# A change to a kernel

A Trainium2 kernel in raw Bass. Each change is traced through the code before it is run; then its result is given, and at the end why.

## The inputs

From the reference program:

~~~python
kernel_name = 'mk_cond_seq_d4_seqx_r8_5e3d57'
~~~

The reference program's inputs, by name, type and shape:

~~~text
x: float32 [32, 32, 128]
itok_B_0_15: int32 [32]
itok_B_0_7: int32 [32]
itok_B_0_2: int32 [32]
condB_theta: float32 [32]
condB_phi: float32 [32]
L0_cond_down_W: float32 [32, 128]
L0_cond_down_b: float32 [32]
L0_cond_up_W: float32 [128, 32]
L0_cond_up_b: float32 [128]
L0_cond_expert_W: float32 [16, 32, 32]
L0_cond_expert_b: float32 [16, 32]
L0_cond_domain_emb: float32 [16, 32]
L0_cond_ln_gamma: float32 [128]
L0_cond_ln_beta: float32 [128]
L1_cond_Wi: float32 [8, 128, 512]
L1_cond_bi: float32 [8, 512]
L1_cond_Wo: float32 [8, 512, 128]
L1_cond_bo: float32 [8, 128]
L1_cond_gamma: float32 [8, 128]
L1_cond_beta: float32 [8, 128]
L2_cond_w1_nr: float32 [128, 128]
L2_cond_b1_nr: float32 [128]
L2_cond_w2_nr: float32 [128, 128]
L2_cond_b2_nr: float32 [128]
L2_cond_w1_tsr: float32 [128, 128]
L2_cond_b1_tsr: float32 [128]
L2_cond_w2_tsr: float32 [128, 128]
L2_cond_b2_tsr: float32 [128]
L2_cond_w1_sr: float32 [128, 256]
L2_cond_b1_sr: float32 [256]
L2_cond_w2_sr: float32 [256, 128]
L2_cond_b2_sr: float32 [128]
L2_cond_w3_sr: float32 [128, 128]
L2_cond_b3_sr: float32 [128]
L2_cond_gamma: float32 [128]
L2_cond_beta: float32 [128]
~~~

## The kernel

This version passes the check below. Parts that the changes do not touch are left out, as marked.

~~~python
import concourse.bass as bass
from concourse import mybir
from contextlib import ExitStack
fp32 = mybir.dt.float32
i32 = mybir.dt.int32
ACT = mybir.ActivationFunctionType
ALU = mybir.AluOpType
AX = mybir.AxisListType
ENG = mybir.EngineType
P = 128
B, S, D = 32, 32, 128
NT = B * S // P
BT = P // S
HALF = NT // 2
HC = HALF * P
HB = B // 2
A, E0 = 32, 16
E1, I1 = 8, 512
NC1 = I1 // P
NW = (B + (BT - 1) * E1) // BT
PAD = B * S
WARM_UP = 9
LAG = 3
NXS = 3
WROW = 8
HALF_PI = 1.5707963267948966
EPS0, EPS1, EPS2 = 1e-5, 1e-12, 1e-5
R_BI, R_BO, R_G1, R_BE1, R_G0, R_BE0, R_NR, R_TSR, R_SR, R_SR2, R_LAST = 0, 32, 40, 48, 56, 57, 58, 59, 60, 62, 63
NR = 66
L2_BANK = {(0, 0): 2, (0, 1): 3, (0, 2): 4, (0, 3): 5, (1, 0): 6, (1, 1): 7, (0, 4): 0,
           (1, 2): 1, (1, 3): 2, (1, 4): 4}
LAST_BANK = (3, 5, 6, 7)
L0_BANK = (0, 2, 1, 3)
L2_ORDER = [(0, 0), (0, 1), (0, 2), (0, 3), (1, 0), (1, 1), (0, 4), (1, 2), (1, 3), (1, 4)]
def conditional_layers(nc, x, idx_domain, idx_expert, idx_cond, theta, phi,
# ... lines 36 to 40 left out
    with ctx:
        def sb(name, shape, dt=fp32):
            return ctx.enter_context(nc.sbuf_tensor(name, shape, dt))
        def sem(name):
            return ctx.enter_context(nc.semaphore(name))
        x_tok = sb("x_tok", [P, NT, D])
        xT = sb("xT", [P, NT * P])
        x1T = sb("x1T", [P, PAD + BT * S])
        x2T = sb("x2T", [P, PAD + BT * S])
        x2rT = sb("x2rT", [P, NT * P])
        ident = sb("ident", [P, P])
        vec_rows = sb("vec_rows", [NR, P])
        vecT = sb("vecT", [P, NR])
# ... lines 54 to 61 left out
        dom = sb("dom", [B, 4])
        dom_idx = sb("dom_idx", [B, 1], i32)
        wg = sb("wg", [B, A, A])
        wgT = sb("wgT", [A, A, B])
        eb_rows = sb("eb_rows", [B, A])
        emb_rows = sb("emb_rows", [B, A])
        bsum = sb("bsum", [B, A])
        bsumT = sb("bsumT", [A, B])
        exp_i = sb("exp_i", [B, B], i32)
        exp_f = sb("exp_f", [B, B])
        expcol_i = sb("expcol_i", [B, 1], i32)
        keys = sb("keys", [B, B])
        keycol = sb("keycol", [B, 2])
        before = sb("before", [B, B])
        ones = sb("ones", [B, B])
        iota_r = sb("iota_r", [B, B])
        iota_p = sb("iota_p", [B, 1])
        pad_col = sb("pad_col", [B, BT])
        col_less_pad = sb("col_less_pad", [B, BT, B])
        tri = sb("tri", [B, E1, E1])
        c_lt = sb("c_lt", [B, E1 + 1, B])
        s_cum = sb("s_cum", [B, E1 + 1])
        n_e = sb("n_e", [B, E1])
        c_nw = sb("c_nw", [B, E1, E1])
        nw_e = sb("nw_e", [B, E1])
        c_tri = sb("c_tri", [B, E1, E1])
        cw = sb("cw", [B, E1])
        cwx = sb("cwx", [B, E1])
        base = sb("base", [B, E1])
        c_w = sb("c_w", [B, E1])
        c_s = sb("c_s", [B, E1])
        wv = sb("wv", [B, 6])
        places = sb("places", [B, BT])
        c_slot = sb("c_slot", [B, BT, B])
        slot = sb("slot", [B, BT])
        win_p = sb("win_p", [B, WROW], i32)
        win = sb("win", [1, NW * WROW], i32)
        bat_i = sb("bat_i", [P, B], i32)
        bat = sb("bat", [P, 3, B])
        quad = sb("quad", [P, BT])
        ang_q = sb("ang_q", [P, 2 * NT, BT])
        ang_t = sb("ang_t", [P, 2, NT])
        ang = sb("ang", [P, 8, NT])
        trig = sb("trig", [P, 8, NT])
        last_b = sb("last_b", [P, B])
        c_last = sb("c_last", [P, 2, B])
        warm = sb("warm", [1, 1])
        mhalf = sb("mhalf", [P, HALF])
        stats = sb("stats", [P, 2, HALF, 6])
        mv = sb("mv", [P, 2, HALF, 2])
        vpe = sb("vpe", [P, 2, HALF])
        rstd = sb("rstd", [P, 2, HALF])
        z0 = sb("z0", [P, NT, D])
# ... lines 115 to 129 left out
        g2r = sb("g2r", [P, D])
        be2r = sb("be2r", [P, D])
        u2 = sb("u2", [P, NT, D])
        z2 = sb("z2", [P, NT, D])
# ... lines 134 to 136 left out
        bank = [ctx.enter_context(nc.psum_tensor(f"bank{i}", [P, 512], fp32)) for i in range(8)]
        ld_dom, ld_exp, ld_bat, ld_cond = sem("ld_dom"), sem("ld_exp"), sem("ld_bat"), sem("ld_cond")
        ld_x = [sem(f"ld_x{i}") for i in range(2)]
        ld_vec, ld_du, ld_dcol, ld_upb = sem("ld_vec"), sem("ld_du"), sem("ld_dcol"), sem("ld_upb")
# ... lines 141 to 145 left out
        ident_ready, consts = sem("ident_ready"), sem("consts")
        idx_ready, before_ready, rank_psum, win_ready = (
            sem("idx_ready"), sem("before_ready"), sem("rank_psum"), sem("win_ready"))
        angles_ready, trig_ready = sem("angles_ready"), sem("trig_ready")
        small_psum, small_ready = sem("small_psum"), sem("small_ready")
# ... lines 151 to 153 left out
        o0_psum, mv_ready, rstd_ready = sem("o0_psum"), sem("mv_ready"), sem("rstd_ready")
        z0_ready, z0T_psum, x1_ready = sem("z0_ready"), sem("z0T_psum"), sem("x1_ready")
# ... lines 156 to 163 left out
        dstep = sem("dstep")
        pstep = sem("pstep")
        block = ctx.enter_context(nc.Block())
        def row(v):
            return v.rearrange("(a b) -> a b", a=1)
        def col(v):
            return v.rearrange("(a b) -> a b", b=1)
        def everywhere(v, parts):
            return row(v).to_broadcast([parts, v.shape[0]])
        def tiles(b):
            return bank[b].rearrange("p (k c) -> p k c", c=P)
        def tile0(t):
            return tiles(L0_BANK[t // 2])[:, t % 2, :]
        def up_chunk(w, c):
            return bank[2 + 2 * (w % 2) + c // 2][:, (c % 2) * P:(c % 2 + 1) * P]
        def win_values(engine, w, first, n, top):
            return nc.values_load_multi_w_load_instructions(
                win[0:1, w * WROW + first:w * WROW + first + n], engines=[engine], min_val=0, max_val=top,
                skip_runtime_bounds_check_because="computed on chip as sums of one-hot picks, within the range")[1]
        def window_columns(engine, w):
            return win_values(engine, w, 0, BT, PAD + (BT - 1) * S)
        def window_expert(engine, w):
            return win_values(engine, w, BT, 1, E1 - 1)[0]
        def fours(v, t):
            return v.rearrange("p t (q f) -> p t q f", f=4)[:, t, :, :]
        def trig4(k, t):
            return trig[:, None, k:k + 4, t].to_broadcast([P, D // 4, 4])
        def pairs(v, t):
            return v.rearrange("p t (q a f) -> p t q a f", a=2, f=2)[:, t, :, :, :]
        def trig2(f, t):
            return trig[:, None, 4 + f:8:2, t].to_broadcast([P, D // 4, 2])
# ... lines 195 to 212 left out
            def load_wo(h):
                es = slice(h * E1 // 2, (h + 1) * E1 // 2)
                sp.dma_start(wo[:, es, :, :], Wo[es].rearrange("e (c i) h -> i e c h", i=P)).then_inc(ld_wo, 16)
            def load_wi(w):
                e = window_expert(ENG.SP, w)
                if w >= 3:
                    sp.wait_ge(up_done, 2 * (w - 2))
                sp.dma_start(wi_st[:, w % 3, :],
                             Wi.rearrange("e h i -> (e h) i")[bass.ds(e * P, P), :]).then_inc(ld_wi[w % 3], 16)
# ... lines 222 to 243 left out
        def _(pe):
            T = nc.tensor
# ... lines 246 to 248 left out
            for h in range(2):
# ... lines 250 to 253 left out
                if h == 0:
                    pe.wait_ge(ld_du, 32)
                    T.transpose(bank[6][:, 0:A], down_rows[:, :], ident[0:A, 0:A])
                    T.transpose(bank[6][0:A, P:2 * P], up_rows[:, :], ident[:, :]).then_inc(small_psum, 1)
            pe.wait_ge(small_ready, 1)
            for h in range(2):
                pe.wait_ge(xT_ready, h + 1)
                T.matmul(bank[2 + h][0:A, :], downT[:, :], xT[:, h * HC:(h + 1) * HC],
                         start=True, stop=True).then_inc(hid_psum, 1)
            pe.wait_ge(before_ready, 1)
            T.matmul(bank[7][0:B, 0:B], ones[:, :], before[:, :], start=True, stop=True).then_inc(rank_psum, 1)
            pe.wait_ge(wgT_ready, 1)
            for h in range(2):
                pe.wait_ge(hid_ready, h + 1)
                for k in range(HB):
                    b = h * HB + k
# ... lines 270 to 276 left out
            for h in range(2):
                pe.wait_ge(hid2_ready, h + 1)
                for k in range(HALF):
# ... lines 280 to 283 left out
                    if k % 2:
                        last.then_inc(o0_psum, 1)
            for h in range(2):
                pe.wait_ge(z0_ready, h + 1)
                for k in range(HALF):
                    last = T.transpose(bank[4 + h][:, k * P:(k + 1) * P], z0[:, h * HALF + k, :], ident[:, :])
                last.then_inc(z0T_psum, 1)
            def up(w):
                pe.wait_ge(ld_wi[w % 3], 16 * (w // 3 + 1))
                pe.wait_ge(xs_ready, w + 1)
                if w >= 2:
                    pe.wait_ge(gelu_done, 2 * (w - 1))
                for c in range(NC1):
                    last = T.matmul(up_chunk(w, c), wi_st[:, w % 3, c * P:(c + 1) * P],
                                    xs[:, w % NXS, :], start=True, stop=True)
                    if c % 2:
                        last.then_inc(up_done, 1)
            def down(w, e):
                pe.wait_ge(xr_ready, w + 1)
                if w >= 2:
                    pe.wait_ge(z1_ready, w - 1)
                o = bank[6 + w % 2][:, 0:D]
                T.matmul(o, xrT[:, w % 2, :], ident[:, :], start=True, stop=False)
                for c in range(NC1):
                    pe.wait_ge(gelu_done, 2 * w + c // 2 + 1)
                    last = T.matmul(o, hT[:, w % 2, c * P:(c + 1) * P], wo[:, bass.ds(e, 1), c, :],
                                    start=False, stop=(c == NC1 - 1))
                last.then_inc(down_done, 1)
            def backT(w):
                pe.wait_ge(z1_ready, w + 1)
                if w >= 2:
                    pe.wait_ge(x2_done, w - 1)
                T.transpose(bank[w % 2][:, 0:P], z1[:, w % LAG, :], ident[:, :]).then_inc(z1T_done, 1)
# ... lines 317 to 330 left out
            def first_layer(h, k):
                T.matmul(bank[L2_BANK[h, k]][:, :], w1[:, k, :], x2T[:, h * HC:(h + 1) * HC],
                         start=True, stop=True).then_inc(l2_psum, 1)
            def second_layer(h):
                b = bank[L2_BANK[h, 4]][:, :]
                T.matmul(b, w2s[:, 0, :], h2[:, h, 2, :], start=True, stop=False)
                T.matmul(b, w2s[:, 1, :], h2[:, h, 3, :], start=False, stop=True).then_inc(l2_psum, 1)
# ... lines 338 to 361 left out
        def _(act):
            V = nc.scalar
            act.dma_start(down_rows[:, :], down_W).then_inc(ld_du, 16)
            act.dma_start(up_rows[:, :], up_W).then_inc(ld_du, 16)
            act.dma_start(down_col[:, :], col(down_b)).then_inc(ld_dcol, 16)
            act.dma_start(upT[A:A + 1, :], row(up_b)).then_inc(ld_upb, 16)
            act.wait_ge(consts, 1)
            V.activation(warm[:, :], quad[0:1, 0:1], ACT.Sin)
            for h in range(2):
                act.wait_ge(xT_psum, h + 1)
                V.copy(xT[:, h * HC:(h + 1) * HC], bank[h][:, :]).then_inc(xT_ready, 1)
                if h == 0:
                    act.wait_ge(small_psum, 1)
                    V.copy(downT[:, :], bank[6][:, 0:A]).then_inc(small_ready, 1)
            V.copy(upT[0:A, :], bank[6][0:A, P:2 * P]).then_inc(small_ready, 1)
            act.wait_ge(angles_ready, 1)
            V.activation(trig[:, :, :], ang[:, :, :], ACT.Sin).then_inc(trig_ready, 1)
            act.wait_ge(ld_dcol, 16)
            for h in range(2):
                act.wait_ge(hid_psum, h + 1)
                V.activation(hid[:, h * HC:(h + 1) * HC], bank[2 + h][0:A, :], ACT.Gelu,
                             bias=down_col[:, 0:1]).then_inc(hid_ready, 1)
            act.wait_ge(small_psum, 2)
            V.copy(vecT[:, :], bank[6][:, 2 * P:2 * P + NR]).then_inc(small_ready, 1)
            act.wait_ge(small_ready, 3)
            act.wait_ge(z0T_psum, 1)
            V.activation(x1T[:, 0:HC], bank[4][:, :], ACT.Identity, bias=vecT[:, R_BE0:R_BE0 + 1],
                         scale=vecT[:, R_G0:R_G0 + 1]).then_inc(x1_ready, 1)
            act.wait_ge(ld_win, 16)
            for w in range(NW + LAG):
                v = w - LAG
# ... lines 393 to 419 left out
        def _(dve):
            V = nc.vector
            steps = [0]
            def then(ins):
                steps[0] += 1
                ins.then_inc(dstep, 1)
                dve.wait_ge(dstep, steps[0])
            V.memset(x1T[:, PAD:PAD + BT * S], 0.0)
            V.memset(ones[:, :], 1.0)
# ... lines 429 to 436 left out
            dve.wait_ge(ld_exp, 32)
            dve.wait_ge(consts, 1)
            V.tensor_copy(exp_f[:, :], exp_i[:, :])
            then(V.tensor_copy(keycol[:, 0:1], expcol_i[:, :]))
            V.scalar_tensor_tensor(keys[:, :], exp_f[:, :], float(B), iota_r[:, :], ALU.mult, ALU.add)
            then(V.scalar_tensor_tensor(keycol[:, 1:2], keycol[:, 0:1], float(B), iota_p[:, :], ALU.mult, ALU.add))
            V.tensor_scalar(before[:, :], keys[:, :], keycol[:, 1:2], None, ALU.is_gt).then_inc(before_ready, 1)
            then(V.tensor_tensor(c_lt[:, :, :], exp_f[:, None, :].to_broadcast([B, E1 + 1, B]),
                                 iota_r[:, 0:E1 + 1, None].to_broadcast([B, E1 + 1, B]), ALU.is_lt))
            then(V.tensor_reduce(s_cum[:, :], c_lt[:, :, :], AX.X, ALU.add))
            then(V.tensor_tensor(n_e[:, :], s_cum[:, 1:E1 + 1], s_cum[:, 0:E1], ALU.subtract))
            then(V.scalar_tensor_tensor(c_nw[:, :, :], iota_r[:, None, 0:E1].to_broadcast([B, E1, E1]), float(BT),
                                        n_e[:, :, None].to_broadcast([B, E1, E1]), ALU.mult, ALU.is_lt))
            then(V.tensor_reduce(nw_e[:, :], c_nw[:, :, :], AX.X, ALU.add))
            dve.wait_ge(ld_bat, 32)
            then(V.tensor_tensor(ang_q[:, :, :], bat[:, 1:3, :].rearrange("p n (t r) -> p (n t) r", r=BT),
                                 quad[:, None, :].to_broadcast([P, 2 * NT, BT]), ALU.mult))
            then(V.tensor_reduce(ang_t.rearrange("p n t -> p (n t)"), ang_q[:, :, :], AX.X, ALU.add))
            for i in range(2):
                V.tensor_scalar(ang[:, 2 * i:2 * i + 2, :], ang_t[:, i:i + 1, :].to_broadcast([P, 2, NT]),
                                -1.0, HALF_PI, ALU.mult, ALU.add)
                V.tensor_copy(ang[:, 4 + 2 * i, :], ang_t[:, i, :])
                last = V.tensor_scalar(ang[:, 5 + 2 * i, :], ang_t[:, i, :], -1.0, None, ALU.mult)
            last.then_inc(angles_ready, 1)
            dve.wait_ge(ld_wg, 16)
            then(V.tensor_scalar(wg[:, :, :], wg[:, :, :], dom[:, 2:3], None, ALU.mult))
            diagonal = wg.rearrange("b o a -> b (o a)")[:, ::A + 1]
            then(V.tensor_scalar(diagonal, diagonal, dom[:, 3:4], None, ALU.add))
            V.transpose(wgT.rearrange("a o b -> a (o b)"), wg.rearrange("b o a -> b (o a)")).then_inc(wgT_ready, 1)
            dve.wait_ge(ld_eb, 32)
            then(V.scalar_tensor_tensor(bsum[:, :], eb_rows[:, :], dom[:, 2:3], emb_rows[:, :], ALU.mult, ALU.add))
            then(V.transpose(bsumT[:, :], bsum[:, :]))
            then(V.tensor_tensor(c_tri[:, :, :], tri[:, :, :], nw_e[:, None, :].to_broadcast([B, E1, E1]), ALU.mult))
            then(V.tensor_reduce(cw[:, :], c_tri[:, :, :], AX.X, ALU.add))
            V.tensor_scalar(c_w[:, :], cw[:, :], iota_p[:, 0:1], None, ALU.is_le)
            then(V.tensor_tensor(cwx[:, :], cw[:, :], nw_e[:, :], ALU.subtract))
            V.scalar_tensor_tensor(base[:, :], cwx[:, :], -float(BT), s_cum[:, 0:E1], ALU.mult, ALU.add)
            then(V.tensor_reduce(wv[:, 0:1], c_w[:, :], AX.X, ALU.add))
            V.tensor_scalar(wv[:, 1:2], wv[:, 0:1], float(E1), None, ALU.is_lt)
            V.tensor_scalar(win_p[:, BT:BT + 1], wv[:, 0:1], float(E1 - 1), None, ALU.min)
            V.tensor_scalar(wv[:, 2:3], iota_p[:, :], float(BT), -float(B), ALU.mult, ALU.add)
            then(V.scalar_tensor_tensor(c_s[:, :], iota_r[:, 0:E1], wv[:, 0:1], base[:, :], ALU.is_equal, ALU.mult))
            then(V.tensor_reduce(wv[:, 3:4], c_s[:, :], AX.X, ALU.add))
            then(V.tensor_tensor(wv[:, 4:5], wv[:, 3:4], wv[:, 2:3], ALU.add))
            then(V.tensor_scalar(wv[:, 5:6], wv[:, 4:5], wv[:, 1:2], float(B), ALU.mult, ALU.add))
            then(V.tensor_scalar(places[:, :], iota_r[:, 0:BT], wv[:, 5:6], None, ALU.add))
            dve.wait_ge(rank_psum, 1)
            then(V.tensor_tensor(c_slot[:, :, :], bank[7][0:B, None, 0:B].to_broadcast([B, BT, B]),
                                 places[:, :, None].to_broadcast([B, BT, B]), ALU.is_equal))
            then(V.tensor_tensor(c_slot[:, :, :], c_slot[:, :, :], col_less_pad[:, :, :], ALU.mult))
            then(V.tensor_reduce(slot[:, :], c_slot[:, :, :], AX.X, ALU.add))
            V.tensor_tensor(win_p[:, 0:BT], slot[:, :], pad_col[:, :], ALU.add).then_inc(win_ready, 1)
            dve.wait_ge(ld_upb, 16)
            for h in range(2):
                dve.wait_ge(hid2_psum, h + 1)
                V.tensor_tensor(hid2[0:A, h * HC:(h + 1) * HC].rearrange("o (b s) -> o b s", s=S),
                                bank[4 + h][0:A, :].rearrange("o (b s) -> o b s", s=S),
                                bsumT[:, h * HB:(h + 1) * HB, None].to_broadcast([A, HB, S]),
                                ALU.add).then_inc(hid2_ready, 1)
            for h in range(2):
                for k in range(HALF):
                    dve.wait_ge(o0_psum, 2 * h + k // 2 + 1)
                    last = V.bn_stats(stats[:, h, k, :], tile0(h * HALF + k))
                then(last)
                for k in range(HALF):
                    last = V.bn_aggr(mv[:, h, k, :], stats[:, h, k, :])
                last.then_inc(mv_ready, 1)
            for h in range(2):
                dve.wait_ge(rstd_ready, h + 1)
                dve.wait_ge(mv_ready, h + 1)
                for k in range(HALF):
                    t = h * HALF + k
                    last = V.tensor_scalar(z0[:, t, :], tile0(t), mv[:, h, k, 0:1], rstd[:, h, k:k + 1],
                                           ALU.subtract, ALU.mult)
                last.then_inc(z0_ready, 1)
            dve.wait_ge(small_ready, 3)
            dve.wait_ge(z0T_psum, 2)
            V.tensor_scalar(x1T[:, HC:2 * HC], bank[5][:, :], vecT[:, R_G0:R_G0 + 1],
                            vecT[:, R_BE0:R_BE0 + 1], ALU.mult, ALU.add).then_inc(x1_ready, 1)
            dve.wait_ge(ld_cond, 16)
# ... lines 517 to 522 left out
            def residual(w, e):
                dve.wait_ge(xs_ready, w + 1)
                if w >= 2:
                    dve.wait_ge(down_done, w - 1)
                V.tensor_scalar(xrT[:, w % 2, :], xs[:, w % NXS, :], vecT[:, bass.ds(e + R_BO, 1)], None,
                                ALU.add).then_inc(xr_ready, 1)
            def norm_stats(w):
                dve.wait_ge(down_done, w + 1)
                then(V.bn_stats(st1[:, w % 2, :], bank[6 + w % 2][:, 0:D]))
                V.bn_aggr(mv1[:, w % 2, :], st1[:, w % 2, :]).then_inc(mv1_ready, 1)
            def normalize(w):
                dve.wait_ge(mv1_ready, w + 1)
                dve.wait_ge(rstd1_ready, w + 1)
                if w >= LAG:
                    dve.wait_ge(z1T_done, w - LAG + 1)
                V.tensor_scalar(z1[:, w % LAG, :], bank[6 + w % 2][:, 0:D], mv1[:, w % 2, 0:1],
                                rstd1[:, w % 2, 0:1], ALU.subtract, ALU.mult).then_inc(z1_ready, 1)
            def scatter(w, e, cols):
                dve.wait_ge(z1T_done, w + 1)
                if w:
                    dve.wait_ge(x2_done, w)
                for j, c in enumerate(cols):
                    last = V.tensor_scalar(x2T[:, bass.ds(c, S)], bank[w % 2][:, j * S:(j + 1) * S],
                                           vecT[:, bass.ds(e + R_G1, 1)], vecT[:, bass.ds(e + R_BE1, 1)],
                                           ALU.mult, ALU.add)
                last.then_inc(x2_done, 1)
            dve.wait_ge(ld_win, 16)
            for w in range(NW + LAG):
                scatters = w >= LAG and (w - LAG) % 2 == 0
                if scatters:
                    e_old, cols = window_expert(ENG.DVE, w - LAG), window_columns(ENG.DVE, w - LAG)
                if w < NW:
                    residual(w, window_expert(ENG.DVE, w))
                if 1 <= w <= NW:
                    norm_stats(w - 1)
                if scatters:
                    scatter(w - LAG, e_old, cols)
                if 1 <= w <= NW:
                    normalize(w - 1)
            def mask(h, c, t, n):
                dve.wait_ge(l2_gelu, n)
                t3 = t.rearrange("p (b s) -> p b s", s=S)
                V.scalar_tensor_tensor(t3, bat[:, 0, h * HB:(h + 1) * HB, None].to_broadcast([P, HB, S]), float(c),
                                       t3, ALU.is_equal, ALU.mult).then_inc(masked, 1)
            def l2_stats(g):
                dve.wait_ge(last_psum, g + 1)
                h, k0 = g // 2, 2 * (g % 2)
                for k in range(2):
                    last = V.bn_stats(stats[:, h, k0 + k, :], tiles(LAST_BANK[g])[:, k, :])
                then(last)
                for k in range(2):
                    last = V.bn_aggr(mv[:, h, k0 + k, :], stats[:, h, k0 + k, :])
                last.then_inc(mv_ready, 1)
                dve.wait_ge(mv_ready, 3 + g)
                dve.wait_ge(ld_rows, 32)
                for k in range(2):
                    V.scalar_tensor_tensor(u2[:, 2 * g + k, :], tiles(LAST_BANK[g])[:, k, :],
                                           mv[:, h, k0 + k, 0:1], g2r[:, :], ALU.subtract, ALU.mult
                                           ).then_inc(u2_ready, 1)
            def l2_out(g):
                h, k0 = g // 2, 2 * (g % 2)
                dve.wait_ge(rstd_ready, 3 + g)
                for k in range(2):
                    t = 2 * g + k
                    dve.wait_ge(u2_ready, t + 1)
                    V.scalar_tensor_tensor(z2[:, t, :], u2[:, t, :], rstd[:, h, k0 + k:k0 + k + 1], be2r[:, :],
                                           ALU.mult, ALU.add).then_inc(z2_ready, 1)
                dve.wait_ge(trig_ready, 1)
                for k in range(2):
                    t = 2 * g + k
                    dve.wait_ge(z2_ready, t + 1)
                    V.tensor_tensor(fours(y_a, t), fours(z2, t), trig4(0, t), ALU.mult).then_inc(ya_ready, 1)
                for k in range(2):
                    t = 2 * g + k
                    dve.wait_ge(ya_ready, t + 1)
                    dve.wait_ge(yb_ready, t + 1)
                    V.tensor_tensor(y[:, t, :], y_a[:, t, :], y_b[:, t, :], ALU.add).then_inc(y_ready, 1)
# ... lines 600 to 620 left out
        def _(pool):
            V = nc.gpsimd
            steps = [0]
            def then(ins):
                steps[0] += 1
                ins.then_inc(pstep, 1)
                pool.wait_ge(pstep, steps[0])
# ... lines 628 to 631 left out
            V.affine_select(ident[:, :], ident[:, :], [[1, P]], ALU.not_equal, 1.0, base=0,
                            channel_multiplier=-1).then_inc(ident_ready, 1)
            V.iota(iota_r[:, :], [[1, B]], base=0, channel_multiplier=0, allow_small_or_imprecise_dtypes=True)
            V.iota(iota_p[:, :], [[0, 1]], base=0, channel_multiplier=1, allow_small_or_imprecise_dtypes=True)
            V.iota(pad_col[:, :], [[S, BT]], base=PAD, channel_multiplier=0, allow_small_or_imprecise_dtypes=True)
# ... lines 637 to 649 left out
            pool.wait_ge(win_ready, 1)
            pool.dma_start(win.rearrange("a (w n) -> a w n", n=WROW), win_p[0:NW, :]).then_inc(ld_win, 16)
            def rstd_of(n, h, ks, eps):
                pool.wait_ge(mv_ready, n + 1)
                then(V.tensor_scalar(vpe[:, h, ks], mv[:, h, ks, 1], eps, None, ALU.add))
                V.tensor_tensor(rstd[:, h, ks], vpe[:, h, ks], mhalf[:, ks], ALU.pow).then_inc(rstd_ready, 1)
            for h in range(2):
                rstd_of(h, h, slice(0, HALF), EPS0)
            pool.wait_ge(ld_win, 16)
            pool.wait_ge(x1_ready, 2)
            def gather(w):
                cols = window_columns(ENG.Pool, w)
                if w >= NXS:
                    pool.wait_ge(up_done, 2 * (w - NXS + 1))
                    pool.wait_ge(xr_ready, w - NXS + 1)
                for j, c in enumerate(cols):
                    last = V.tensor_copy(xs[:, w % NXS, j * S:(j + 1) * S], x1T[:, bass.ds(c, S)])
                last.then_inc(xs_ready, 1)
            for w in range(NXS - 1):
                gather(w)
            for w in range(NW):
# ... lines 671 to 673 left out
                then(V.tensor_scalar(vpe1[:, w % 2, :], mv1[:, w % 2, 1:2], EPS1, None, ALU.add))
                V.tensor_tensor(rstd1[:, w % 2, :], vpe1[:, w % 2, :], mhalf[:, 0:1], ALU.pow).then_inc(rstd1_ready, 1)
                if w + NXS < NW:
                    gather(w + NXS)
            pool.wait_ge(trig_ready, 1)
            for g in range(NT // 2):
                rstd_of(2 + g, g // 2, slice(2 * (g % 2), 2 * (g % 2) + 2), EPS2)
                for t in (2 * g, 2 * g + 1):
                    pool.wait_ge(z2_ready, t + 1)
                    for f in range(2):
                        last = V.tensor_tensor(pairs(y_b, t)[:, :, :, f], pairs(z2, t)[:, :, :, 1 - f],
                                               trig2(f, t), ALU.mult)
                    last.then_inc(yb_ready, 1)
_INS = ['x', 'itok_B_0_15', 'itok_B_0_7', 'itok_B_0_2', 'condB_theta', 'condB_phi',
# ... lines 688 to 694 left out
def kernel(**inputs):
# ... lines 696 to 700 left out
    for name in _INS:
        a = np.ascontiguousarray(inputs[name])
        arrays[f"in_{name}"] = a
        args.append(nc.dram_tensor(f"in_{name}", a.shape, mybir.dt.from_np(a.dtype), kind="ExternalInput").ap())
    out = nc.dram_tensor("out_x", (B, S, D), fp32, kind="ExternalOutput").ap()
# ... lines 706 to 708 left out
~~~

## The check

Each version is built for the chip and then run in the instruction-level simulator with its race detector on. The run must end, and the outputs must be finite and agree with the reference within bounds. A version can fail by a data race, a semaphore race, a deadlock, NaN or inf, wrong values, a read of memory that it has not written, or a refusal by the build. The simulator fills memory that was never written with NaN and refuses most reads of bytes that still belong to an earlier tile.

## Change 1, to the kernel above

~~~diff
--- before.py
+++ after.py
@@ -21,9 +21,12 @@
 PAD = B * S
 WARM_UP = 9
 LAG = 3
-NXS = 3
+NXS = 4
 WROW = 8
 HALF_PI = 1.5707963267948966
+TWO_PI_HIGH = 6.28125
+TWO_PI_LOW = 4 * HALF_PI - TWO_PI_HIGH
+ROUND = 1.5 * 2.0 ** 23
 EPS0, EPS1, EPS2 = 1e-5, 1e-12, 1e-5
 R_BI, R_BO, R_G1, R_BE1, R_G0, R_BE0, R_NR, R_TSR, R_SR, R_SR2, R_LAST = 0, 32, 40, 48, 56, 57, 58, 59, 60, 62, 63
 NR = 66
@@ -72,15 +75,16 @@
         expcol_i = sb("expcol_i", [B, 1], i32)
         keys = sb("keys", [B, B])
         keycol = sb("keycol", [B, 2])
-        before = sb("before", [B, B])
+        before = sb("before", [B, B + E1 + 1])
         ones = sb("ones", [B, B])
         iota_r = sb("iota_r", [B, B])
         iota_p = sb("iota_p", [B, 1])
+        place_32 = sb("place_32", [B, BT])
+        win_place = sb("win_place", [B, 1])
         pad_col = sb("pad_col", [B, BT])
         col_less_pad = sb("col_less_pad", [B, BT, B])
         tri = sb("tri", [B, E1, E1])
-        c_lt = sb("c_lt", [B, E1 + 1, B])
-        s_cum = sb("s_cum", [B, E1 + 1])
+        first = sb("first", [B, E1 + 1])
         n_e = sb("n_e", [B, E1])
         c_nw = sb("c_nw", [B, E1, E1])
         nw_e = sb("nw_e", [B, E1])
@@ -90,7 +94,7 @@
         base = sb("base", [B, E1])
         c_w = sb("c_w", [B, E1])
         c_s = sb("c_s", [B, E1])
-        wv = sb("wv", [B, 6])
+        wv = sb("wv", [B, 2])
         places = sb("places", [B, BT])
         c_slot = sb("c_slot", [B, BT, B])
         slot = sb("slot", [B, BT])
@@ -102,15 +106,17 @@
         ang_q = sb("ang_q", [P, 2 * NT, BT])
         ang_t = sb("ang_t", [P, 2, NT])
         ang = sb("ang", [P, 8, NT])
+        turns = sb("turns", [P, 8, NT])
+        whole = sb("whole", [P, 8, NT])
         trig = sb("trig", [P, 8, NT])
         last_b = sb("last_b", [P, B])
         c_last = sb("c_last", [P, 2, B])
-        warm = sb("warm", [1, 1])
-        mhalf = sb("mhalf", [P, HALF])
-        stats = sb("stats", [P, 2, HALF, 6])
-        mv = sb("mv", [P, 2, HALF, 2])
-        vpe = sb("vpe", [P, 2, HALF])
-        rstd = sb("rstd", [P, 2, HALF])
+        warm = sb("warm", [1, 2])
+        mhalf = sb("mhalf", [P, 2])
+        stats = sb("stats", [P, NT, 6])
+        mv = sb("mv", [P, NT, 2])
+        vpe = sb("vpe", [P, NT])
+        rstd = sb("rstd", [P, NT])
         z0 = sb("z0", [P, NT, D])
         wi_st = sb("wi_st", [P, 3, I1])
         wo = sb("wo", [P, E1, NC1, D])
@@ -255,13 +261,13 @@
                     pe.wait_ge(ld_du, 32)
                     T.transpose(bank[6][:, 0:A], down_rows[:, :], ident[0:A, 0:A])
                     T.transpose(bank[6][0:A, P:2 * P], up_rows[:, :], ident[:, :]).then_inc(small_psum, 1)
+            pe.wait_ge(before_ready, 1)
+            T.matmul(bank[7][0:B, 0:B + E1 + 1], ones[:, :], before[:, :], start=True, stop=True).then_inc(rank_psum, 1)
             pe.wait_ge(small_ready, 1)
             for h in range(2):
                 pe.wait_ge(xT_ready, h + 1)
                 T.matmul(bank[2 + h][0:A, :], downT[:, :], xT[:, h * HC:(h + 1) * HC],
                          start=True, stop=True).then_inc(hid_psum, 1)
-            pe.wait_ge(before_ready, 1)
-            T.matmul(bank[7][0:B, 0:B], ones[:, :], before[:, :], start=True, stop=True).then_inc(rank_psum, 1)
             pe.wait_ge(wgT_ready, 1)
             for h in range(2):
                 pe.wait_ge(hid_ready, h + 1)
@@ -283,10 +289,11 @@
                     last = T.matmul(o, hid2[:, t * P:(t + 1) * P], upT[:, :], start=False, stop=True)
                     if k % 2:
                         last.then_inc(o0_psum, 1)
-            for h in range(2):
-                pe.wait_ge(z0_ready, h + 1)
-                for k in range(HALF):
-                    last = T.transpose(bank[4 + h][:, k * P:(k + 1) * P], z0[:, h * HALF + k, :], ident[:, :])
+            pe.wait_ge(small_ready, 3)
+            for g in range(NT // 2):
+                pe.wait_ge(z0_ready, g + 1)
+                for k in range(2):
+                    last = T.transpose(bank[4 + g][:, k * P:(k + 1) * P], z0[:, 2 * g + k, :], ident[:, :])
                 last.then_inc(z0T_psum, 1)
             def up(w):
                 pe.wait_ge(ld_wi[w % 3], 16 * (w // 3 + 1))
@@ -366,7 +373,7 @@
             act.dma_start(down_col[:, :], col(down_b)).then_inc(ld_dcol, 16)
             act.dma_start(upT[A:A + 1, :], row(up_b)).then_inc(ld_upb, 16)
             act.wait_ge(consts, 1)
-            V.activation(warm[:, :], quad[0:1, 0:1], ACT.Sin)
+            V.activation(warm[:, 0:1], quad[0:1, 0:1], ACT.Gelu)
             for h in range(2):
                 act.wait_ge(xT_psum, h + 1)
                 V.copy(xT[:, h * HC:(h + 1) * HC], bank[h][:, :]).then_inc(xT_ready, 1)
@@ -374,8 +381,6 @@
                     act.wait_ge(small_psum, 1)
                     V.copy(downT[:, :], bank[6][:, 0:A]).then_inc(small_ready, 1)
             V.copy(upT[0:A, :], bank[6][0:A, P:2 * P]).then_inc(small_ready, 1)
-            act.wait_ge(angles_ready, 1)
-            V.activation(trig[:, :, :], ang[:, :, :], ACT.Sin).then_inc(trig_ready, 1)
             act.wait_ge(ld_dcol, 16)
             for h in range(2):
                 act.wait_ge(hid_psum, h + 1)
@@ -383,10 +388,14 @@
                              bias=down_col[:, 0:1]).then_inc(hid_ready, 1)
             act.wait_ge(small_psum, 2)
             V.copy(vecT[:, :], bank[6][:, 2 * P:2 * P + NR]).then_inc(small_ready, 1)
+            act.wait_ge(angles_ready, 1)
+            V.activation(trig[:, :, :], ang[:, :, :], ACT.Sin).then_inc(trig_ready, 1)
+            V.activation(warm[:, 1:2], quad[0:1, 0:1], ACT.Gelu)
             act.wait_ge(small_ready, 3)
-            act.wait_ge(z0T_psum, 1)
-            V.activation(x1T[:, 0:HC], bank[4][:, :], ACT.Identity, bias=vecT[:, R_BE0:R_BE0 + 1],
-                         scale=vecT[:, R_G0:R_G0 + 1]).then_inc(x1_ready, 1)
+            for g in (0, 2):
+                act.wait_ge(z0T_psum, g + 1)
+                V.activation(x1T[:, g * 2 * P:(g + 1) * 2 * P], bank[4 + g][:, 0:2 * P], ACT.Identity,
+                             bias=vecT[:, R_BE0:R_BE0 + 1], scale=vecT[:, R_G0:R_G0 + 1]).then_inc(x1_ready, 1)
             act.wait_ge(ld_win, 16)
             for w in range(NW + LAG):
                 v = w - LAG
@@ -424,6 +433,12 @@
                 steps[0] += 1
                 ins.then_inc(dstep, 1)
                 dve.wait_ge(dstep, steps[0])
+            def step(ins):
+                steps[0] += 1
+                ins.then_inc(dstep, 1)
+                return steps[0]
+            def after(number):
+                dve.wait_ge(dstep, number)
             V.memset(x1T[:, PAD:PAD + BT * S], 0.0)
             V.memset(ones[:, :], 1.0)
             V.memset(hid2[A:A + 1, :], 1.0)
@@ -440,86 +455,98 @@
             then(V.tensor_copy(keycol[:, 0:1], expcol_i[:, :]))
             V.scalar_tensor_tensor(keys[:, :], exp_f[:, :], float(B), iota_r[:, :], ALU.mult, ALU.add)
             then(V.scalar_tensor_tensor(keycol[:, 1:2], keycol[:, 0:1], float(B), iota_p[:, :], ALU.mult, ALU.add))
-            V.tensor_scalar(before[:, :], keys[:, :], keycol[:, 1:2], None, ALU.is_gt).then_inc(before_ready, 1)
-            then(V.tensor_tensor(c_lt[:, :, :], exp_f[:, None, :].to_broadcast([B, E1 + 1, B]),
-                                 iota_r[:, 0:E1 + 1, None].to_broadcast([B, E1 + 1, B]), ALU.is_lt))
-            then(V.tensor_reduce(s_cum[:, :], c_lt[:, :, :], AX.X, ALU.add))
-            then(V.tensor_tensor(n_e[:, :], s_cum[:, 1:E1 + 1], s_cum[:, 0:E1], ALU.subtract))
-            then(V.scalar_tensor_tensor(c_nw[:, :, :], iota_r[:, None, 0:E1].to_broadcast([B, E1, E1]), float(BT),
-                                        n_e[:, :, None].to_broadcast([B, E1, E1]), ALU.mult, ALU.is_lt))
-            then(V.tensor_reduce(nw_e[:, :], c_nw[:, :, :], AX.X, ALU.add))
-            dve.wait_ge(ld_bat, 32)
-            then(V.tensor_tensor(ang_q[:, :, :], bat[:, 1:3, :].rearrange("p n (t r) -> p (n t) r", r=BT),
-                                 quad[:, None, :].to_broadcast([P, 2 * NT, BT]), ALU.mult))
-            then(V.tensor_reduce(ang_t.rearrange("p n t -> p (n t)"), ang_q[:, :, :], AX.X, ALU.add))
-            for i in range(2):
-                V.tensor_scalar(ang[:, 2 * i:2 * i + 2, :], ang_t[:, i:i + 1, :].to_broadcast([P, 2, NT]),
-                                -1.0, HALF_PI, ALU.mult, ALU.add)
-                V.tensor_copy(ang[:, 4 + 2 * i, :], ang_t[:, i, :])
-                last = V.tensor_scalar(ang[:, 5 + 2 * i, :], ang_t[:, i, :], -1.0, None, ALU.mult)
-            last.then_inc(angles_ready, 1)
+            V.tensor_scalar(before[:, 0:B], keys[:, :], keycol[:, 1:2], None, ALU.is_gt)
+            V.tensor_scalar(before[:, B:], iota_r[:, 0:E1 + 1], keycol[:, 0:1], None, ALU.is_gt
+                            ).then_inc(before_ready, 1)
+            rank, s_cum = bank[7][0:B, 0:B], bank[7][0:B, B:B + E1 + 1]
+            dve.wait_ge(rank_psum, 1)
+            V.tensor_scalar(first[:, :], s_cum, win_place[:, 0:1], None, ALU.add)
             dve.wait_ge(ld_wg, 16)
-            then(V.tensor_scalar(wg[:, :, :], wg[:, :, :], dom[:, 2:3], None, ALU.mult))
+            scaled = step(V.tensor_scalar(wg[:, :, :], wg[:, :, :], dom[:, 2:3], None, ALU.mult))
+            after(scaled)
+            n = step(V.tensor_tensor(n_e[:, :], first[:, 1:E1 + 1], first[:, 0:E1], ALU.subtract))
             diagonal = wg.rearrange("b o a -> b (o a)")[:, ::A + 1]
-            then(V.tensor_scalar(diagonal, diagonal, dom[:, 3:4], None, ALU.add))
+            unit = step(V.tensor_scalar(diagonal, diagonal, dom[:, 3:4], None, ALU.add))
+            after(n)
+            n = step(V.scalar_tensor_tensor(c_nw[:, :, :], iota_r[:, None, 0:E1].to_broadcast([B, E1, E1]), float(BT),
+                                            n_e[:, :, None].to_broadcast([B, E1, E1]), ALU.mult, ALU.is_lt))
+            after(unit)
             V.transpose(wgT.rearrange("a o b -> a (o b)"), wg.rearrange("b o a -> b (o a)")).then_inc(wgT_ready, 1)
+            after(n)
+            n = step(V.tensor_reduce(nw_e[:, :], c_nw[:, :, :], AX.X, ALU.add))
             dve.wait_ge(ld_eb, 32)
-            then(V.scalar_tensor_tensor(bsum[:, :], eb_rows[:, :], dom[:, 2:3], emb_rows[:, :], ALU.mult, ALU.add))
-            then(V.transpose(bsumT[:, :], bsum[:, :]))
-            then(V.tensor_tensor(c_tri[:, :, :], tri[:, :, :], nw_e[:, None, :].to_broadcast([B, E1, E1]), ALU.mult))
+            bias = step(V.scalar_tensor_tensor(bsum[:, :], eb_rows[:, :], dom[:, 2:3], emb_rows[:, :],
+                                               ALU.mult, ALU.add))
+            after(n)
+            n = step(V.tensor_tensor(c_tri[:, :, :], tri[:, :, :], nw_e[:, None, :].to_broadcast([B, E1, E1]),
+                                     ALU.mult))
+            after(bias)
+            bias = step(V.transpose(bsumT[:, :], bsum[:, :]))
+            after(n)
             then(V.tensor_reduce(cw[:, :], c_tri[:, :, :], AX.X, ALU.add))
             V.tensor_scalar(c_w[:, :], cw[:, :], iota_p[:, 0:1], None, ALU.is_le)
-            then(V.tensor_tensor(cwx[:, :], cw[:, :], nw_e[:, :], ALU.subtract))
-            V.scalar_tensor_tensor(base[:, :], cwx[:, :], -float(BT), s_cum[:, 0:E1], ALU.mult, ALU.add)
-            then(V.tensor_reduce(wv[:, 0:1], c_w[:, :], AX.X, ALU.add))
-            V.tensor_scalar(wv[:, 1:2], wv[:, 0:1], float(E1), None, ALU.is_lt)
-            V.tensor_scalar(win_p[:, BT:BT + 1], wv[:, 0:1], float(E1 - 1), None, ALU.min)
-            V.tensor_scalar(wv[:, 2:3], iota_p[:, :], float(BT), -float(B), ALU.mult, ALU.add)
-            then(V.scalar_tensor_tensor(c_s[:, :], iota_r[:, 0:E1], wv[:, 0:1], base[:, :], ALU.is_equal, ALU.mult))
-            then(V.tensor_reduce(wv[:, 3:4], c_s[:, :], AX.X, ALU.add))
-            then(V.tensor_tensor(wv[:, 4:5], wv[:, 3:4], wv[:, 2:3], ALU.add))
-            then(V.tensor_scalar(wv[:, 5:6], wv[:, 4:5], wv[:, 1:2], float(B), ALU.mult, ALU.add))
-            then(V.tensor_scalar(places[:, :], iota_r[:, 0:BT], wv[:, 5:6], None, ALU.add))
-            dve.wait_ge(rank_psum, 1)
-            then(V.tensor_tensor(c_slot[:, :, :], bank[7][0:B, None, 0:B].to_broadcast([B, BT, B]),
-                                 places[:, :, None].to_broadcast([B, BT, B]), ALU.is_equal))
-            then(V.tensor_tensor(c_slot[:, :, :], c_slot[:, :, :], col_less_pad[:, :, :], ALU.mult))
-            then(V.tensor_reduce(slot[:, :], c_slot[:, :, :], AX.X, ALU.add))
-            V.tensor_tensor(win_p[:, 0:BT], slot[:, :], pad_col[:, :], ALU.add).then_inc(win_ready, 1)
-            dve.wait_ge(ld_upb, 16)
-            for h in range(2):
+            n = step(V.tensor_tensor(cwx[:, :], cw[:, :], nw_e[:, :], ALU.subtract))
+            def add_bias(h):
                 dve.wait_ge(hid2_psum, h + 1)
                 V.tensor_tensor(hid2[0:A, h * HC:(h + 1) * HC].rearrange("o (b s) -> o b s", s=S),
                                 bank[4 + h][0:A, :].rearrange("o (b s) -> o b s", s=S),
                                 bsumT[:, h * HB:(h + 1) * HB, None].to_broadcast([A, HB, S]),
                                 ALU.add).then_inc(hid2_ready, 1)
-            for h in range(2):
-                for k in range(HALF):
-                    dve.wait_ge(o0_psum, 2 * h + k // 2 + 1)
-                    last = V.bn_stats(stats[:, h, k, :], tile0(h * HALF + k))
-                then(last)
-                for k in range(HALF):
-                    last = V.bn_aggr(mv[:, h, k, :], stats[:, h, k, :])
-                last.then_inc(mv_ready, 1)
-            for h in range(2):
-                dve.wait_ge(rstd_ready, h + 1)
-                dve.wait_ge(mv_ready, h + 1)
-                for k in range(HALF):
-                    t = h * HALF + k
-                    last = V.tensor_scalar(z0[:, t, :], tile0(t), mv[:, h, k, 0:1], rstd[:, h, k:k + 1],
-                                           ALU.subtract, ALU.mult)
-                last.then_inc(z0_ready, 1)
+            after(bias)
+            dve.wait_ge(ld_upb, 16)
+            add_bias(0)
+            after(n)
+            V.tensor_reduce(wv[:, 0:1], c_w[:, :], AX.X, ALU.add)
+            n = step(V.scalar_tensor_tensor(base[:, :], cwx[:, :], -float(BT), first[:, 0:E1], ALU.mult, ALU.add))
+            add_bias(1)
+            after(n)
+            V.tensor_scalar(win_p[:, BT:BT + 1], wv[:, 0:1], float(E1 - 1), None, ALU.min)
+            then(V.scalar_tensor_tensor(c_s[:, :], iota_r[:, 0:E1], wv[:, 0:1], base[:, :], ALU.is_equal, ALU.mult))
+            then(V.tensor_reduce(wv[:, 1:2], c_s[:, :], AX.X, ALU.add))
+            then(V.tensor_scalar(places[:, :], place_32[:, :], wv[:, 1:2], None, ALU.add))
+            for j in range(BT):
+                last = V.scalar_tensor_tensor(c_slot[:, j, :], rank, places[:, j:j + 1], col_less_pad[:, j, :],
+                                              ALU.is_equal, ALU.mult)
+            then(last)
+            then(V.tensor_reduce(slot[:, :], c_slot[:, :, :], AX.X, ALU.add))
+            V.tensor_tensor(win_p[:, 0:BT], slot[:, :], pad_col[:, :], ALU.add).then_inc(win_ready, 1)
+            dve.wait_ge(ld_cond, 16)
             dve.wait_ge(small_ready, 3)
-            dve.wait_ge(z0T_psum, 2)
-            V.tensor_scalar(x1T[:, HC:2 * HC], bank[5][:, :], vecT[:, R_G0:R_G0 + 1],
-                            vecT[:, R_BE0:R_BE0 + 1], ALU.mult, ALU.add).then_inc(x1_ready, 1)
-            dve.wait_ge(ld_cond, 16)
             then(V.tensor_copy(bat[:, 0, :], bat_i[:, :]))
             then(V.tensor_scalar(last_b[:, :], bat[:, 0, :], 0.0, vecT[:, R_LAST:R_LAST + 1], ALU.is_equal, ALU.mult))
             for c in (1, 2):
                 then(V.tensor_scalar(c_last[:, c - 1, :], bat[:, 0, :], float(c),
                                      vecT[:, R_LAST + c:R_LAST + c + 1], ALU.is_equal, ALU.mult))
                 then(V.tensor_tensor(last_b[:, :], last_b[:, :], c_last[:, c - 1, :], ALU.add))
+            def l0_stats(g):
+                dve.wait_ge(o0_psum, g + 1)
+                for t in (2 * g, 2 * g + 1):
+                    last = V.bn_stats(stats[:, t, :], tile0(t))
+                then(last)
+                for t in (2 * g, 2 * g + 1):
+                    last = V.bn_aggr(mv[:, t, :], stats[:, t, :])
+                last.then_inc(mv_ready, 1)
+            def l0_normalize(g):
+                dve.wait_ge(rstd_ready, g + 1)
+                dve.wait_ge(mv_ready, g + 1)
+                for t in (2 * g, 2 * g + 1):
+                    last = V.tensor_scalar(z0[:, t, :], tile0(t), mv[:, t, 0:1], rstd[:, t:t + 1],
+                                           ALU.subtract, ALU.mult)
+                last.then_inc(z0_ready, 1)
+            def l0_scale(g):
+                dve.wait_ge(z0T_psum, g + 1)
+                V.tensor_scalar(x1T[:, g * 2 * P:(g + 1) * 2 * P], bank[4 + g][:, 0:2 * P], vecT[:, R_G0:R_G0 + 1],
+                                vecT[:, R_BE0:R_BE0 + 1], ALU.mult, ALU.add).then_inc(x1_ready, 1)
+            l0_stats(0)
+            l0_stats(1)
+            l0_normalize(0)
+            l0_stats(2)
+            l0_normalize(1)
+            l0_stats(3)
+            l0_normalize(2)
+            l0_scale(1)
+            l0_normalize(3)
+            l0_scale(3)
             def residual(w, e):
                 dve.wait_ge(xs_ready, w + 1)
                 if w >= 2:
@@ -547,16 +574,18 @@
                                            ALU.mult, ALU.add)
                 last.then_inc(x2_done, 1)
             dve.wait_ge(ld_win, 16)
+            e_next = window_expert(ENG.DVE, 0)
             for w in range(NW + LAG):
-                scatters = w >= LAG and (w - LAG) % 2 == 0
-                if scatters:
-                    e_old, cols = window_expert(ENG.DVE, w - LAG), window_columns(ENG.DVE, w - LAG)
                 if w < NW:
-                    residual(w, window_expert(ENG.DVE, w))
+                    residual(w, e_next)
                 if 1 <= w <= NW:
                     norm_stats(w - 1)
-                if scatters:
+                if w >= LAG and (w - LAG) % 2 == 0:
                     scatter(w - LAG, e_old, cols)
+                if w + 1 < NW:
+                    e_next = window_expert(ENG.DVE, w + 1)
+                if w + 1 >= LAG and (w + 1 - LAG) % 2 == 0 and w + 1 - LAG < NW:
+                    e_old, cols = window_expert(ENG.DVE, w + 1 - LAG), window_columns(ENG.DVE, w + 1 - LAG)
                 if 1 <= w <= NW:
                     normalize(w - 1)
             def mask(h, c, t, n):
@@ -566,26 +595,24 @@
                                        t3, ALU.is_equal, ALU.mult).then_inc(masked, 1)
             def l2_stats(g):
                 dve.wait_ge(last_psum, g + 1)
-                h, k0 = g // 2, 2 * (g % 2)
                 for k in range(2):
-                    last = V.bn_stats(stats[:, h, k0 + k, :], tiles(LAST_BANK[g])[:, k, :])
+                    last = V.bn_stats(stats[:, 2 * g + k, :], tiles(LAST_BANK[g])[:, k, :])
                 then(last)
                 for k in range(2):
-                    last = V.bn_aggr(mv[:, h, k0 + k, :], stats[:, h, k0 + k, :])
+                    last = V.bn_aggr(mv[:, 2 * g + k, :], stats[:, 2 * g + k, :])
                 last.then_inc(mv_ready, 1)
-                dve.wait_ge(mv_ready, 3 + g)
+                dve.wait_ge(mv_ready, NT // 2 + g + 1)
                 dve.wait_ge(ld_rows, 32)
                 for k in range(2):
                     V.scalar_tensor_tensor(u2[:, 2 * g + k, :], tiles(LAST_BANK[g])[:, k, :],
-                                           mv[:, h, k0 + k, 0:1], g2r[:, :], ALU.subtract, ALU.mult
+                                           mv[:, 2 * g + k, 0:1], g2r[:, :], ALU.subtract, ALU.mult
                                            ).then_inc(u2_ready, 1)
             def l2_out(g):
-                h, k0 = g // 2, 2 * (g % 2)
-                dve.wait_ge(rstd_ready, 3 + g)
+                dve.wait_ge(rstd_ready, NT // 2 + g + 1)
                 for k in range(2):
                     t = 2 * g + k
                     dve.wait_ge(u2_ready, t + 1)
-                    V.scalar_tensor_tensor(z2[:, t, :], u2[:, t, :], rstd[:, h, k0 + k:k0 + k + 1], be2r[:, :],
+                    V.scalar_tensor_tensor(z2[:, t, :], u2[:, t, :], rstd[:, t:t + 1], be2r[:, :],
                                            ALU.mult, ALU.add).then_inc(z2_ready, 1)
                 dve.wait_ge(trig_ready, 1)
                 for k in range(2):
@@ -633,6 +660,8 @@
                             channel_multiplier=-1).then_inc(ident_ready, 1)
             V.iota(iota_r[:, :], [[1, B]], base=0, channel_multiplier=0, allow_small_or_imprecise_dtypes=True)
             V.iota(iota_p[:, :], [[0, 1]], base=0, channel_multiplier=1, allow_small_or_imprecise_dtypes=True)
+            V.iota(place_32[:, :], [[1, BT]], base=B, channel_multiplier=0, allow_small_or_imprecise_dtypes=True)
+            V.iota(win_place[:, :], [[0, 1]], base=-B, channel_multiplier=BT, allow_small_or_imprecise_dtypes=True)
             V.iota(pad_col[:, :], [[S, BT]], base=PAD, channel_multiplier=0, allow_small_or_imprecise_dtypes=True)
             V.iota(col_less_pad[:, :, :], [[-S, BT], [S, B]], base=-PAD, channel_multiplier=0,
                    allow_small_or_imprecise_dtypes=True)
@@ -647,18 +676,40 @@
                 pool.indirect_dma_start(out=dst[:, :], out_offset=None, in_=src,
                                         in_offset=bass.IndirectOffsetOnAxis(ap=dom_idx[:, 0:1], axis=0)
                                         ).then_inc(done, 16)
+            pool.wait_ge(ld_bat, 32)
+            pool.wait_ge(consts, 1)
+            then(V.tensor_tensor(ang_q[:, :, :], bat[:, 1:3, :].rearrange("p n (t r) -> p (n t) r", r=BT),
+                                 quad[:, None, :].to_broadcast([P, 2 * NT, BT]), ALU.mult))
+            then(V.tensor_tensor(ang_q[:, :, 0:2], ang_q[:, :, 0:2], ang_q[:, :, 2:4], ALU.add))
+            then(V.tensor_tensor(ang_t.rearrange("p n t -> p (n t)"), ang_q[:, :, 0], ang_q[:, :, 1], ALU.add))
+            for i in range(2):
+                V.tensor_scalar(ang[:, 2 * i:2 * i + 2, :], ang_t[:, i:i + 1, :].to_broadcast([P, 2, NT]),
+                                -1.0, HALF_PI, ALU.mult, ALU.add)
+                V.tensor_copy(ang[:, 4 + 2 * i, :], ang_t[:, i, :])
+                last = V.tensor_scalar(ang[:, 5 + 2 * i, :], ang_t[:, i, :], -1.0, None, ALU.mult)
+            then(last)
+            then(V.tensor_scalar(turns[:, :, :], ang[:, :, :], 1 / (4 * HALF_PI), ROUND, ALU.mult, ALU.add))
+            then(V.tensor_scalar(turns[:, :, :], turns[:, :, :], ROUND, None, ALU.subtract))
+            for n, part in enumerate((TWO_PI_HIGH, TWO_PI_LOW)):
+                then(V.tensor_scalar(whole[:, :, :], turns[:, :, :], -part, None, ALU.mult))
+                last = V.tensor_tensor(ang[:, :, :], ang[:, :, :], whole[:, :, :], ALU.add)
+                if n == 0:
+                    then(last)
+            last.then_inc(angles_ready, 1)
             pool.wait_ge(win_ready, 1)
             pool.dma_start(win.rearrange("a (w n) -> a w n", n=WROW), win_p[0:NW, :]).then_inc(ld_win, 16)
-            def rstd_of(n, h, ks, eps):
+            def rstd_of(n, g, eps):
                 pool.wait_ge(mv_ready, n + 1)
-                then(V.tensor_scalar(vpe[:, h, ks], mv[:, h, ks, 1], eps, None, ALU.add))
-                V.tensor_tensor(rstd[:, h, ks], vpe[:, h, ks], mhalf[:, ks], ALU.pow).then_inc(rstd_ready, 1)
-            for h in range(2):
-                rstd_of(h, h, slice(0, HALF), EPS0)
+                ts = slice(2 * g, 2 * g + 2)
+                then(V.tensor_scalar(vpe[:, ts], mv[:, ts, 1], eps, None, ALU.add))
+                V.tensor_tensor(rstd[:, ts], vpe[:, ts], mhalf[:, :], ALU.pow).then_inc(rstd_ready, 1)
+            for g in range(NT // 2):
+                rstd_of(g, g, EPS0)
             pool.wait_ge(ld_win, 16)
-            pool.wait_ge(x1_ready, 2)
             def gather(w):
                 cols = window_columns(ENG.Pool, w)
+                if w == 0:
+                    pool.wait_ge(x1_ready, NT // 2)
                 if w >= NXS:
                     pool.wait_ge(up_done, 2 * (w - NXS + 1))
                     pool.wait_ge(xr_ready, w - NXS + 1)
@@ -677,7 +728,7 @@
                     gather(w + NXS)
             pool.wait_ge(trig_ready, 1)
             for g in range(NT // 2):
-                rstd_of(2 + g, g // 2, slice(2 * (g % 2), 2 * (g % 2) + 2), EPS2)
+                rstd_of(NT // 2 + g, g, EPS2)
                 for t in (2 * g, 2 * g + 1):
                     pool.wait_ge(z2_ready, t + 1)
                     for f in range(2):
~~~

### Trace

1. Hunks in order.
- Constants: `NXS` 3→4; `TWO_PI_HIGH`, `TWO_PI_LOW`, `ROUND` new.
- SBUF: `before` [32,49]; `place_32`, `win_place`, `first`, `turns`, `whole` new; `c_lt`, `s_cum` gone as tensors; `wv` two columns; `stats`, `mv`, `vpe`, `rstd` indexed by tile; `mhalf` [P,2]; `warm` [1,2].
- PE: rank matmul moved up and widened to 49 columns of bank 7; z0 transposes in four pairs to banks 4–7, after `small_ready` 3.
- ACT: Gelu warm-ups; Sin later; `x1T` for g=0,2.
- DVE: `step`/`after`; angles removed; window arithmetic rewritten; layer 0 in pairs; window registers loaded a trip early; layer 2 indices.
- Pool: two iotas, angles with range reduction, `rstd_of` by pair, `x1_ready` wait of `NT // 2` = 4 inside `gather(0)`.

2. Rank matmul. Two DVE writes fill `before[:, 0:B]` and `before[:, B:]`; only the second carries `before_ready`. Could PE read the first early? The Trainium skill's PSUM page calls the VectorE queue strict FIFO, and its VectorE page says a next op does not start until the pipe empties; both run on one engine, so the increment on the later one covers the earlier. The added columns hold `iota_r > keycol[:, 0:1]`; summed over partitions by `ones`, column j counts experts below j, which is the old `s_cum`. 49 fp32 = 196 bytes, inside one bank.

3. Does the moved matmul block PE? It needs `before_ready`, which needs `ld_exp` 32, `consts` and earlier DVE work, none printed as dependent on later PE work. DVE then waits `rank_psum` 1 before `wgT_ready`; PE has already issued rank before waiting for `wgT_ready`. No cycle.

4. `first = s_cum + win_place`. `win_place` comes from a Pool iota placed between the iotas that DVE already reads after `consts`; the line incrementing `consts` is left out (637 to 649), after this spot. Value: 4w−32 on partition w. One PSUM input, an SBUF pointer scalar: legal.

5. DVE step numbers, with s for `scaled`: n_e s+1, diagonal s+2, c_nw s+3, nw_e s+4, bsum s+5, c_tri s+6, bsumT s+7, cw s+8, cwx s+9, base s+10. `n_e` reads `first`, which has no increment; it precedes `scaled` on the same queue and `after(scaled)` stands between. Diagonal reads `wg` after s. c_nw follows after(s+1). The `wgT` transpose follows after(s+2). nw_e follows after(s+3), c_tri after(s+4), bsumT after(s+5), cw after(s+6). `c_w` and `cwx` follow `then(cw)`. `add_bias(0)` follows after(s+7). The reduce of `c_w` follows after(s+9), and `c_w` was issued before that step. `c_s` reads `wv[:, 0:1]` and `base` after s+10. Every read has its wait. All `dstep` increments come from one queue, so a lower-number wait is met by the same ordered increments.

6. Values. `base` = −4·cwx + s_cum + 4w − 32. With a valid window `wv[:, 1:2]` = old start − 32; with `wv0` = 8 no `iota_r[:, 0:E1]` matches and it is 0. `place_32` adds 32+j. Valid: start+j; invalid: 32+j, which matches no rank 0..31, so `slot` is 0 and the column is PAD. The old code gave the same: `wv4·flag + 32`. The four `scalar_tensor_tensor` calls compute (rank == place)·`col_less_pad`, again one PSUM input. `last` is waited before the reduce.

7. Does `add_bias` create a cycle? It waits `hid2_psum` 1 and 2; PE needs `wgT_ready` (issued) and `hid_ready` from ACT. ACT's Sin now stands after the hid Gelus and vecT copy, so hid needs no angles. None.

8. Pool angles: `ld_bat` 32 and `consts` waited, and `quad` was already read by DVE behind `consts`. Pool reads `bat[:, 1:3, :]` while DVE may write `bat[:, 0, :]`: disjoint bytes. The sum 0:2 += 2:4, then column 0 + 1, gives all BT=4. Each dependent step passes `then`; the six `ang` writes are covered by the last of them, each core keeping to its own partitions. Reduction: adding and subtracting 1.5·2^23 rounds to whole turns; 6.28125 + `TWO_PI_LOW` = 2π. `whole` is rewritten only after `then(last)` at n=0. Sin waits `angles_ready`. No NaN source appears.

9. Layer 0 handshake. DVE: stats 0, 1, normalize 0, stats 2, normalize 1, stats 3, normalize 2, scale 1, normalize 3, scale 3. `l0_stats(g)` waits `o0_psum` g+1, one increment per pair. Pool reaches `rstd_of(0)` after `win_ready`, which DVE has already issued. normalize(g) waits `rstd_ready` g+1, its stats already issued. scale(1) needs `z0T_psum` 2, hence `z0_ready` 2: given. scale(3) needs `z0_ready` 4: given. ACT takes z0T 1 and 3. All four `x1_ready` come.

10. PSUM reuse, the sharpest place. Bank 6 still holds the vecT transpose; `pe.wait_ge(small_ready, 3)` comes after ACT's copies of it. Its producing transpose is in a left-out line, but ACT's vecT copy, the third `small_ready`, needs it, so it precedes these transposes. Bank 7: `rank` was last read before `win_ready`, with `then(last)` ahead of any z0 work, so `z0_ready` 4 orders it. Banks 4/5 were read in `add_bias`, before `hid2_ready`. Later, `up(0)` (banks 2,3), `up(1)` (4,5) and `down` (6,7) follow `xs_ready`, which follows `x1_ready` 4, the last reads of banks 4–7.

11. Could the new DVE waits before layer 0 (`ld_cond`, `small_ready` 3) hang? `small_ready` 3 needs the hid path and, through PE, `wgT_ready`, which DVE has already issued. The `ld_cond` DMA is on a left-out line; nothing printed makes it depend on layer 0.

12. `xs` ring. NW = 56//4 = 14. The prologue gathers 0,1,2; iteration w gathers w+4, up to 13. Window 3 must come from left-out lines 671 to 673, as window 2 did at NXS=3; that is not visible, nor is the shape of `xs`. gather(4) waits `up_done` 2 and `xr_ready` 1, both readers of slot 0; gather(13) waits 20 and 10, through window 9, slot 1. Closed.

13. DVE registers: trip 2 loads window 0 for the scatter at trip 3; trip 14 loads window 12 for trip 15; trip 16 asks 14 < 14, no load. `e_next` stops at w+1 = 13. Correct.

14. Layer 2: `mv_ready` 4+g+1 and `rstd_ready` 4+g+1 match four layer 0 increments. `rstd` reuse is ordered by that `mv_ready` count, that of `mv` against Pool's reads by DVE's layer 0 `rstd_ready` waits, and `mhalf[:, :]` fits [P,2]. The two `warm` columns are disjoint. Buffer growth is small.

15. No fault found. The riskiest access is the z0 transpose into bank 6, which also holds the vecT source, closed by `pe.wait_ge(small_ready, 3)`. The remaining doubt is the unseen gather of window `NXS - 1`. Forecast: it passes.

Verdict before the run: it passes the check (chance of passing: 88 in 100).

### Result

The version passed the check.

## Why change 1 passed

A near version failed with a data race:

~~~text
RaceCondition: Single-core race (core 0)
READ(quad) without proper synchronization with prior op WRITE(quad) which is Pool instruction #19, but this READ is only synchronized with Pool instructions through #18.
Prior Instruction I-2805 :  PL TensorScalarAffineSelect wait:S[pstep]>=2 out=[dt.float32@quad_set:[[4, 128], [1, 4]]] in=[R[Pool_zero], dt.float32@quad_set:[[4, 128], [1, 4]]] base=31 pattern=[[32, 4]] channel_multiplier=-1 compare_op=AluOpType.is_ge fill_value=nan  update:S[consts]++1
[cut]
~~~

From that version to this one:

~~~diff
--- before.py
+++ after.py
@@ -678,4 +678,5 @@
                                         ).then_inc(done, 16)
             pool.wait_ge(ld_bat, 32)
+            pool.wait_ge(consts, 1)
             then(V.tensor_tensor(ang_q[:, :, :], bat[:, 1:3, :].rearrange("p n (t r) -> p (n t) r", r=BT),
                                  quad[:, None, :].to_broadcast([P, 2 * NT, BT]), ALU.mult))
~~~

The risky place is the block added to the Pool queue. Its first `V.tensor_tensor(ang_q[:, :, :], ...)` reads `quad[:, None, :]`, which Pool itself also fills.

The near version differs by one line, `pool.wait_ge(consts, 1)`, and its message says READ(quad) was synchronized with Pool only through #18. The last writer is #19, an affine select I-2805 that ends with `S[consts]++1`. The printed part of the message does not name the reader. It is this multiply: the added line stands right before it, and the other printed reads of `quad`, ACT's two warm-ups, stand behind `act.wait_ge(consts, 1)`.

The deciding rule comes from the message: an earlier instruction on the same queue does not by itself order a read of its output; a wait on its increment does. Neither `pool.wait_ge(ld_bat, 32)` nor any wait before it covers #19; by the message they reach only #18. Before the change DVE did this multiply behind `dve.wait_ge(consts, 1)`, so moving it to Pool left that wait behind.

On a chip (not run) both instructions span 128 partitions from start 0. The Trainium skill's GPSIMD page has each core begin the next instruction after its own share, so this pair does not cross cores. The message is stricter than that page.

The trace in hindsight. The forecast was right. Step 8 decided it: of "`ld_bat` 32 and `consts` waited", the `consts` wait is the line the near version lacks, though step 15 ranked the bank 6 transpose as riskiest.

Step 2 is incomplete in "a next op does not start until the pipe empties": the same VectorE page adds that a next op that is not held starts earlier, and that DRAIN is no data-visibility fence. The run reports no race there.

Steps 1 and 2 also miscount the rank matmul: `E1` is 8 (16 is `E0`), so `B + E1 + 1` is 41, `before` is [32, 41], and the output is 41 fp32 = 164 bytes, not 49 and 196. It still fits one bank, so the conclusion stands. In step 6 the column of an unused place is PAD + 32j, by `pad_col`, and is PAD only for j = 0.

These recounts hold: 14 windows, `gather(13)` waiting 20 and 10, base at s+10, `x1_ready` at 4. Step 12 rested on left-out lines for window 3 and the shape of `xs`, and steps 4, 10 and 11 partly on left-out lines; the pass settles those doubts for the simulator only.

To carry over. When work moves to the engine that also writes one of its operands, carry over the wait on that writer's increment, as here `consts` for `quad`; the checker does not take same-queue order for it.
